# A change to a kernel

A Trainium2 kernel in Tile for eight cores. Each change is traced through the code before it is run; then its result is given, and at the end why.

## The inputs

From the reference program:

~~~python
kernel_name = 'mk_flamingo_gated_d1_seqx_r4_1fc376'
~~~

The reference program's inputs, by name, type and shape, before any split over the cores:

~~~text
x: bfloat16 [16, 128, 1024]
ctx_4096: bfloat16 [16, 128, 1024]
mask_1x1xSxS2_ff0: bfloat16 [1, 1, 128, 128]
g_xattn: bfloat16 [1]
g_ffn: bfloat16 [1]
L0_xattn_q_proj_w: bfloat16 [4096, 1024]
L0_xattn_k_proj_w: bfloat16 [1024, 1024]
L0_xattn_v_proj_w: bfloat16 [1024, 1024]
L0_xattn_o_proj_w: bfloat16 [1024, 4096]
L0_xattn_q_norm_w: bfloat16 [128]
L0_xattn_k_norm_w: bfloat16 [128]
L0_ffn_A: bfloat16 [64, 16, 1024]
L0_ffn_B: bfloat16 [64, 1024, 16]
L0_ffn_Wr: bfloat16 [64, 1024]
~~~

## The kernel

This version passes the check below.

~~~python
from contextlib import ExitStack
from concourse import mybir
from concourse.masks import make_identity
BF = mybir.dt.bfloat16
F32 = mybir.dt.float32
ACT = mybir.ActivationFunctionType
ALU = mybir.AluOpType
X = mybir.AxisListType.X
P = 128
D = 1024
NB = 2
TOK = 256
KVH = 8
REP = 4
HD = 128
NE = 64
RANK = 16
EPS = 1e-5
def input_shard_spec():
    c = ("core_a", "core_b", "hbm")
    return {"x": (c, None, None), "ctx_4096": (c, None, None)}
def kernel(tc, ins, outs):
    nc = tc.nc
    x = ins["x"]
    ctx = ins["ctx_4096"]
    mask = ins["mask_1x1xSxS2_ff0"]
    wq = ins["L0_xattn_q_proj_w"]
    wk = ins["L0_xattn_k_proj_w"]
    wv = ins["L0_xattn_v_proj_w"]
    wo = ins["L0_xattn_o_proj_w"]
    wa = ins["L0_ffn_A"]
    wb = ins["L0_ffn_B"]
    wr = ins["L0_ffn_Wr"]
    out = outs[0]
    with ExitStack() as es:
        const = es.enter_context(tc.sbuf_pool(name="const", bufs=1))
        wk2 = es.enter_context(tc.sbuf_pool(name="wk2", bufs=2))
        wes = es.enter_context(ExitStack())
        wopool = wes.enter_context(tc.sbuf_pool(name="wopool", bufs=8))
        res = es.enter_context(ExitStack())
        wpool = res.enter_context(tc.sbuf_pool(name="wpool", bufs=4, side="right"))
        ps = es.enter_context(tc.psum_pool(name="ps", bufs=1))
        ident = const.tile([P, P], BF, name="ident")
        make_identity(nc, ident[:])
        ones = const.tile([P, 1], BF, name="ones")
        nc.vector.memset(ones[:], 1.0)
        ctxT = wk2.tile([P, 8, TOK], BF, name="ch", bufs=1)
        nc.sync.dma_start_transpose(ctxT[:], ctx[:, :, :].rearrange("b t d -> (b t) d"))
        def wchunk(src, pool=wpool):
            t = pool.tile([P, 4096], BF, name="w")
            rows, cols = src.shape
            v = t[:].rearrange("p (c r) -> p c r", r=rows)
            nc.sync.dma_start_transpose(v, src)
            return v
        wkT = [wchunk(wk[h * 512:(h + 1) * 512, :]) for h in range(2)]
        g2 = const.tile([P, 2], BF, name="g2")
        nc.gpsimd.dma_start(g2[:, 0:1], ins["g_xattn"][:].partition_broadcast(P))
        nc.gpsimd.dma_start(g2[:, 1:2], ins["g_ffn"][:].partition_broadcast(P))
        nw = const.tile([P, 2], BF, name="nw")
        nc.gpsimd.dma_start(nw[:, 0:1], ins["L0_xattn_q_norm_w"][:].rearrange("(p o) -> p o", o=1))
        nc.gpsimd.dma_start(nw[:, 1:2], ins["L0_xattn_k_norm_w"][:].rearrange("(p o) -> p o", o=1))
        xb = const.tile([P, NB, D], BF, name="xb")
        nc.gpsimd.dma_start(xb[:], x[:, :, :].rearrange("b t d -> t b d"))
        maskb = const.tile([P, P], BF, name="maskb")
        nc.gpsimd.dma_start(maskb[:], mask[:, :, :, :].rearrange("a b q k -> (a b q) k"))
        wvT = [wchunk(wv[h * 512:(h + 1) * 512, :]) for h in range(2)]
        th = const.tile([P, 2], F32, name="th")
        nc.scalar.activation(th[:], g2[:], ACT.Tanh)
        wqk = const.tile([P, 1], F32, name="wqk")
        nc.vector.tensor_tensor(wqk[:], nw[:, 0:1], nw[:, 1:2], ALU.mult)
        epsb = const.tile([P, 2], F32, name="epsb")
        nc.vector.memset(epsb[:, 0:1], EPS)
        nc.vector.memset(epsb[:, 1:2], EPS * HD)
        def rsqrt_into(dst, src, scale, eps_ap):
            nc.scalar.activation(dst, src, ACT.Ln, scale=scale, bias=eps_ap)
            nc.scalar.activation(dst, dst, ACT.Exp, scale=-0.5)
        kT = const.tile([P, NB, KVH, P], BF, name="kT")
        kn = wk2.tile([P, NB, D], BF, name="km", bufs=1)
        for h in range(2):
            for b in range(NB):
                pk = ps.tile([P, 4, HD], F32, name="acc", bufs=3)
                for i in range(8):
                    nc.tensor.matmul(pk[:].rearrange("p a b -> p (a b)"), lhsT=ctxT[:, i, b * P:(b + 1) * P],
                                     rhs=wkT[h][:, i, :], start=(i == 0), stop=(i == 7))
                sq = wk2.tile([P, 4, HD], F32, name="ksq")
                nc.scalar.activation(sq[:], pk[:], ACT.Square)
                ss = wk2.tile([P, 4], F32, name="kss")
                nc.vector.tensor_reduce(ss[:], sq[:], X, ALU.add)
                rk = wk2.tile([P, 4], F32, name="rk")
                rsqrt_into(rk[:], ss[:], 1.0 / HD, epsb[:, 0:1])
                nc.vector.tensor_tensor(
                    kn[:, b, h * 512:(h + 1) * 512].rearrange("p (a b) -> p a b", b=HD), pk[:],
                    rk[:].unsqueeze(2).to_broadcast([P, 4, HD]), ALU.mult)
        for b in range(NB):
            pt = ps.tile([P, D], BF, name="pt", bufs=1)
            for g in range(KVH):
                nc.tensor.transpose(pt[:, g * P:(g + 1) * P], kn[:, b, g * P:(g + 1) * P], ident[:])
            nc.vector.tensor_scalar(kT[:, b, :, :], pt[:].rearrange("p (g t) -> p g t", g=KVH), wqk[:], None, ALU.mult)
        v = const.tile([P, NB, D], BF, name="v")
        for h in range(2):
            for b in range(NB):
                pv = ps.tile([P, 512], F32, name="acc", bufs=3)
                for i in range(8):
                    nc.tensor.matmul(pv[:], lhsT=ctxT[:, i, b * P:(b + 1) * P], rhs=wvT[h][:, i, :],
                                     start=(i == 0), stop=(i == 7))
                nc.scalar.copy(v[:, b, h * 512:(h + 1) * 512], pv[:])
        def layernorm_T(src, dstT_b):
            st = wk2.tile([P, 2, 6], F32, name="st")
            for i in range(2):
                nc.vector.bn_stats(st[:, i, :], src[:, i * 512:(i + 1) * 512])
            mv = wk2.tile([P, 2], F32, name="mv")
            nc.vector.bn_aggr(mv[:], st[:])
            rs = wk2.tile([P, 1], F32, name="rs")
            rsqrt_into(rs[:], mv[:, 1:2], 1.0, epsb[:, 0:1])
            hn = wk2.tile([P, D], BF, name="hn")
            nc.vector.tensor_scalar(hn[:], src, mv[:, 0:1], rs[:], ALU.subtract, ALU.mult)
            pt = ps.tile([P, D], BF, name="pt", bufs=1)
            for i in range(8):
                nc.tensor.transpose(pt[:, i * P:(i + 1) * P], hn[:, i * P:(i + 1) * P], ident[:])
            nc.scalar.copy(dstT_b, pt[:].rearrange("p (i t) -> p i t", i=8))
        hT = const.tile([P, 8, TOK], BF, name="hT")
        for b in range(NB):
            layernorm_T(xb[:, b, :], hT[:, :, b * P:(b + 1) * P])
        aT = const.tile([P, KVH * REP, TOK], BF, name="aT")
        def qproj(g):
            w = wchunk(wq[g * 512:(g + 1) * 512, :])
            qT = wk2.tile([P, REP, TOK], BF, name="qT")
            q2 = wk2.tile([P, REP, TOK], BF, name="q2")
            for hp in range(2):
                pq = ps.tile([P, 2, TOK], F32, name="acc", bufs=3)
                for hh in range(2):
                    h = hp * 2 + hh
                    for i in range(8):
                        nc.tensor.matmul(pq[:, hh, :], lhsT=w[:, i, h * P:(h + 1) * P], rhs=hT[:, i, :],
                                         start=(i == 0), stop=(i == 7))
                nc.vector.tensor_copy(qT[:, hp * 2:hp * 2 + 2, :], pq[:])
                nc.scalar.activation(q2[:, hp * 2:hp * 2 + 2, :], pq[:], ACT.Square)
            pss = ps.tile([P, NB, REP], F32, name="ss", bufs=1)
            for b in range(NB):
                for h in range(REP):
                    nc.tensor.matmul(pss[:, b, h:h + 1], lhsT=q2[:, h, b * P:(b + 1) * P], rhs=ones[:],
                                     start=True, stop=True)
            rq = wk2.tile([P, NB, REP], F32, name="rq")
            rsqrt_into(rq[:], pss[:], 1.0, epsb[:, 1:2])
            return qT, rq
        def attn(g, qT, rq):
            for b in range(NB):
                sc = ps.tile([P, REP, P], F32, name="sc", bufs=2)
                for h in range(REP):
                    nc.tensor.matmul(sc[:, h, :], lhsT=qT[:, h, b * P:(b + 1) * P], rhs=kT[:, b, g, :],
                                     start=True, stop=True)
                s = wk2.tile([P, REP, P], F32, name="s")
                for h in range(REP):
                    nc.vector.scalar_tensor_tensor(s[:, h, :], sc[:, h, :], rq[:, b, h:h + 1], maskb[:],
                                                   ALU.mult, ALU.add)
                nm = wk2.tile([P, REP], F32, name="nm")
                nc.vector.tensor_reduce(nm[:], s[:], X, ALU.max, negate=True)
                e = wk2.tile([P, REP, P], BF, name="e")
                sm = wk2.tile([P, REP], F32, name="sm")
                for h in range(REP):
                    nc.scalar.activation(e[:, h, :], s[:, h, :], ACT.Exp, bias=nm[:, h:h + 1],
                                         accum_out=sm[:, h:h + 1])
                rc = wk2.tile([P, REP], F32, name="rc")
                nc.vector.reciprocal(rc[:], sm[:])
                pn = wk2.tile([P, REP, P], BF, name="pn")
                nc.vector.tensor_tensor(pn[:], e[:], rc[:].unsqueeze(2).to_broadcast([P, REP, P]), ALU.mult)
                pt = ps.tile([P, D], BF, name="pt", bufs=1)
                for h in range(REP):
                    nc.tensor.transpose(pt[:, h * P:(h + 1) * P], pn[:, h, :], ident[:])
                pT = wk2.tile([P, REP * P], BF, name="pT")
                nc.vector.tensor_copy(pT[:], pt[:, :REP * P])
                av = ps.tile([P, REP * P], F32, name="av", bufs=1)
                nc.tensor.matmul(av[:], lhsT=v[:, b, g * P:(g + 1) * P], rhs=pT[:], start=True, stop=True)
                nc.scalar.copy(aT[:, g * REP:(g + 1) * REP, b * P:(b + 1) * P],
                               av[:].rearrange("p (h t) -> p h t", h=REP))
        prev = qproj(0)
        for g in range(KVH):
            nxt = qproj(g + 1) if g + 1 < KVH else None
            attn(g, *prev)
            prev = nxt
        woT = [wchunk(wo[:, g * 512:(g + 1) * 512], wopool) for g in range(KVH)]
        waT = const.tile([P, 8, D], BF, name="waT")
        nc.sync.dma_start_transpose(waT[:], wa[:, :, :].rearrange("k r d -> (k r) d"))
        wrT = const.tile([P, 8, NE], BF, name="wrT")
        nc.sync.dma_start_transpose(wrT[:], wr[:, :])
        res.close()
        bpool = es.enter_context(tc.sbuf_pool(name="bpool", bufs=1, side="right", reuse_waits="tile"))
        bt = bpool.tile([P, 16 * D + 8], BF, name="bt")
        wbv = wb[:, :, :].rearrange("k d r -> k (d r)")
        nc.gpsimd.dma_start(bt[0::2, 8:8 + 16 * D], wbv)
        nc.gpsimd.dma_start(bt[1::2, 0:16 * D], wbv)
        x1 = const.tile([P, NB, D], F32, name="x1")
        h2T = wk2.tile([P, 8, TOK], BF, name="ch", bufs=1)
        for b in range(NB):
            po = [ps.tile([P, 512], F32, name="acc", bufs=3) for _ in range(2)]
            for c in range(KVH * REP):
                for h in range(2):
                    nc.tensor.matmul(po[h][:], lhsT=aT[:, c, b * P:(b + 1) * P],
                                     rhs=woT[c // 4][:, c % 4, h * 512:(h + 1) * 512],
                                     start=(c == 0), stop=(c == KVH * REP - 1))
            for h in range(2):
                sl = slice(h * 512, (h + 1) * 512)
                nc.vector.scalar_tensor_tensor(x1[:, b, sl], po[h][:], th[:, 0:1], xb[:, b, sl], ALU.mult, ALU.add)
            layernorm_T(x1[:, b, :], h2T[:, :, b * P:(b + 1) * P])
        mine = wk2.tile([P, NB, D], BF, name="km", bufs=1)
        for b in range(NB):
            pr = ps.tile([P, NE], F32, name="ss", bufs=1)
            for i in range(8):
                nc.tensor.matmul(pr[:], lhsT=h2T[:, i, b * P:(b + 1) * P], rhs=wrT[:, i, :], start=(i == 0), stop=(i == 7))
            s0 = wk2.tile([P, NE], F32, name="s0")
            nc.vector.tensor_copy(s0[:], pr[:])
            m1 = wk2.tile([P, 8], F32, name="m1")
            nc.vector.max(m1[:], s0[:])
            s1 = wk2.tile([P, NE], F32, name="s1")
            nc.vector.match_replace(s1[:], m1[:], s0[:], -3.0e38)
            m2 = wk2.tile([P, 8], F32, name="m2")
            nc.vector.max(m2[:], s1[:])
            s2 = wk2.tile([P, NE], F32, name="s2")
            nc.vector.match_replace(s2[:], m2[:], s1[:], -3.0e38)
            sel = wk2.tile([P, NE], F32, name="sel")
            nc.vector.tensor_tensor(sel[:], s2[:], s0[:], ALU.is_lt)
            nm1 = wk2.tile([P, 1], F32, name="nm1")
            nc.vector.tensor_scalar(nm1[:], m1[:, 0:1], -1.0, None, ALU.mult)
            eg = wk2.tile([P, NE], F32, name="eg")
            nc.scalar.activation(eg[:], s0[:], ACT.Exp, bias=nm1[:])
            gs = wk2.tile([P, NE], F32, name="gs")
            gsum = wk2.tile([P, 1], F32, name="gsum")
            nc.vector.scalar_tensor_tensor(gs[:], eg[:], 1.0, sel[:], ALU.mult, ALU.mult, accum_out=gsum[:])
            gd = wk2.tile([P, NE, 2], BF, name="gd")
            nc.vector.tensor_copy(gd[:], gs[:].unsqueeze(2).to_broadcast([P, NE, 2]))
            fs = wk2.tile([P, 1], F32, name="fs")
            nc.vector.reciprocal(fs[:], gsum[:])
            nc.vector.tensor_scalar(fs[:], fs[:], th[:, 1:2], 2.0, ALU.mult, ALU.mult)
            pg = ps.tile([P, D], BF, name="pt", bufs=1)
            nc.tensor.transpose(pg[:, 0:P], gd[:].rearrange("p k h -> p (k h)"), ident[:])
            gT = wk2.tile([P, P], BF, name="gT")
            nc.scalar.copy(gT[:], pg[:, 0:P])
            hg = wk2.tile([P, 8, P], BF, name="hg")
            for jp in range(2):
                ph = ps.tile([P, 4, P], F32, name="sc", bufs=2)
                for jj in range(4):
                    j = jp * 4 + jj
                    for i in range(8):
                        nc.tensor.matmul(ph[:, jj, :], lhsT=waT[:, i, j::8],
                                         rhs=h2T[:, i, b * P:(b + 1) * P], start=(i == 0), stop=(i == 7))
                nc.vector.tensor_tensor(hg[:, jp * 4:jp * 4 + 4, :], ph[:],
                                        gT[:].unsqueeze(1).to_broadcast([P, 4, P]), ALU.mult)
            for h in range(2):
                pb = ps.tile([P, 512], F32, name="acc", bufs=3)
                bv = bt[:, 8 + h * 512 * RANK - 0: 8 + (h + 1) * 512 * RANK].rearrange("p (d r) -> p d r", r=RANK)
                for j in range(8):
                    nc.tensor.matmul(pb[:], lhsT=hg[:, j, :], rhs=bv[:, :, j], start=(j == 0), stop=(j == 7))
                sl = slice(h * 512, (h + 1) * 512)
                nc.vector.scalar_tensor_tensor(mine[:, b, sl], pb[:], fs[:], x1[:, b, sl], ALU.mult, ALU.add)
        wes.close()
        late = es.enter_context(tc.sbuf_pool(name="late", bufs=1, reuse_waits="tile"))
        every = late.tile([P, 8, NB * D], BF, name="every")
        with tc.collective(replica_groups=[list(range(8))], shared_outs=[every[:]], sems=1) as cc:
            (recv,) = cc.sems
            inc = cc.remote_dma_broadcast_einops(every[:], mine[:].rearrange("p b d -> p (b d)"), remote_sem=recv,
                                                 repeat="R p f -> S p R f")
            cc.wait_inc(recv, inc, acquire=[every[:]])
        nc.sync.dma_start(out=out[:, :, :].rearrange("(r b) p d -> p r b d", b=NB),
                          in_=every[:].rearrange("p r (b d) -> p r b d", b=NB))
~~~

## The check

Each version is built for the chip and then run in the instruction-level simulator with its race detector on. The run must end, and the outputs must be finite and agree with the reference within bounds. A version can fail by a data race, a semaphore race, a deadlock, NaN or inf, wrong values, a read of memory that it has not written, or a refusal by the build. The simulator fills memory that was never written with NaN and refuses most reads of bytes that still belong to an earlier tile. Tile gives a tile its slot at its first write; tiles of one tag take their slots in the order in which the code first writes them, while other ready work may be reordered; a deadlock over slots is found when the kernel is built.

## Change 1, to the kernel above

~~~diff
--- before.py
+++ after.py
@@ -1,6 +1,7 @@
 from contextlib import ExitStack
 from concourse import mybir
 from concourse.masks import make_identity
+from concourse.replica_groups import get_cc_xor_peer_info
 BF = mybir.dt.bfloat16
 F32 = mybir.dt.float32
 ACT = mybir.ActivationFunctionType
@@ -44,6 +45,12 @@
         make_identity(nc, ident[:])
         ones = const.tile([P, 1], BF, name="ones")
         nc.vector.memset(ones[:], 1.0)
+        nc.scalar.preload_act_table_set("natural_log_exp_and_others")
+        warm = const.tile([P, 512], BF, name="warm")
+        nc.vector.memset(warm[:], 0.0)
+        for i in range(9):
+            pw = ps.tile([P, 512], F32, name="acc", bufs=3)
+            nc.tensor.matmul(pw[:], lhsT=warm[:, 0:P], rhs=warm[:], start=True, stop=True)
         ctxT = wk2.tile([P, 8, TOK], BF, name="ch", bufs=1)
         nc.sync.dma_start_transpose(ctxT[:], ctx[:, :, :].rearrange("b t d -> (b t) d"))
         def wchunk(src, pool=wpool):
@@ -52,7 +59,7 @@
             v = t[:].rearrange("p (c r) -> p c r", r=rows)
             nc.sync.dma_start_transpose(v, src)
             return v
-        wkT = [wchunk(wk[h * 512:(h + 1) * 512, :]) for h in range(2)]
+        wkT = [wchunk(wk[h * 512:(h + 1) * 512, :], wopool) for h in range(2)]
         g2 = const.tile([P, 2], BF, name="g2")
         nc.gpsimd.dma_start(g2[:, 0:1], ins["g_xattn"][:].partition_broadcast(P))
         nc.gpsimd.dma_start(g2[:, 1:2], ins["g_ffn"][:].partition_broadcast(P))
@@ -63,9 +70,26 @@
         nc.gpsimd.dma_start(xb[:], x[:, :, :].rearrange("b t d -> t b d"))
         maskb = const.tile([P, P], BF, name="maskb")
         nc.gpsimd.dma_start(maskb[:], mask[:, :, :, :].rearrange("a b q k -> (a b q) k"))
-        wvT = [wchunk(wv[h * 512:(h + 1) * 512, :]) for h in range(2)]
+        wvT = [wchunk(wv[h * 512:(h + 1) * 512, :], wopool) for h in range(2)]
+        wqT = [wchunk(wq[g * 512:(g + 1) * 512, :]) for g in range(4)]
+        woT = [wchunk(wo[:, g * 512:(g + 1) * 512], wopool) for g in range(2)]
+        waT = const.tile([P, 8, D], BF, name="waT")
+        wrT = const.tile([P, 8, NE], BF, name="wrT")
+        def more_loads(g):
+            if g + 4 < KVH:
+                wqT.append(wchunk(wq[(g + 4) * 512:(g + 5) * 512, :]))
+                for o in {0: (2, 3, 4), 1: (5, 6, 7)}.get(g, ()):
+                    woT.append(wchunk(wo[:, o * 512:(o + 1) * 512], wopool))
+                if g == 2:
+                    nc.sync.dma_start_transpose(waT[:], wa[:, :, :].rearrange("k r d -> (k r) d"))
+                if g == 3:
+                    nc.sync.dma_start_transpose(wrT[:], wr[:, :])
         th = const.tile([P, 2], F32, name="th")
-        nc.scalar.activation(th[:], g2[:], ACT.Tanh)
+        nc.vector.tensor_scalar(th[:], g2[:], 20.0, -20.0, ALU.min, ALU.max)
+        nc.scalar.activation(th[:], th[:], ACT.Exp, scale=2.0)
+        nc.vector.tensor_scalar(th[:], th[:], 1.0, None, ALU.add)
+        nc.vector.reciprocal(th[:], th[:])
+        nc.vector.tensor_scalar(th[:], th[:], -2.0, 1.0, ALU.mult, ALU.add)
         wqk = const.tile([P, 1], F32, name="wqk")
         nc.vector.tensor_tensor(wqk[:], nw[:, 0:1], nw[:, 1:2], ALU.mult)
         epsb = const.tile([P, 2], F32, name="epsb")
@@ -123,7 +147,7 @@
             layernorm_T(xb[:, b, :], hT[:, :, b * P:(b + 1) * P])
         aT = const.tile([P, KVH * REP, TOK], BF, name="aT")
         def qproj(g):
-            w = wchunk(wq[g * 512:(g + 1) * 512, :])
+            w = wqT[g]
             qT = wk2.tile([P, REP, TOK], BF, name="qT")
             q2 = wk2.tile([P, REP, TOK], BF, name="q2")
             for hp in range(2):
@@ -175,14 +199,10 @@
                                av[:].rearrange("p (h t) -> p h t", h=REP))
         prev = qproj(0)
         for g in range(KVH):
+            more_loads(g)
             nxt = qproj(g + 1) if g + 1 < KVH else None
             attn(g, *prev)
             prev = nxt
-        woT = [wchunk(wo[:, g * 512:(g + 1) * 512], wopool) for g in range(KVH)]
-        waT = const.tile([P, 8, D], BF, name="waT")
-        nc.sync.dma_start_transpose(waT[:], wa[:, :, :].rearrange("k r d -> (k r) d"))
-        wrT = const.tile([P, 8, NE], BF, name="wrT")
-        nc.sync.dma_start_transpose(wrT[:], wr[:, :])
         res.close()
         bpool = es.enter_context(tc.sbuf_pool(name="bpool", bufs=1, side="right", reuse_waits="tile"))
         bt = bpool.tile([P, 16 * D + 8], BF, name="bt")
@@ -202,8 +222,12 @@
                 sl = slice(h * 512, (h + 1) * 512)
                 nc.vector.scalar_tensor_tensor(x1[:, b, sl], po[h][:], th[:, 0:1], xb[:, b, sl], ALU.mult, ALU.add)
             layernorm_T(x1[:, b, :], h2T[:, :, b * P:(b + 1) * P])
+        wes.close()
+        late = es.enter_context(tc.sbuf_pool(name="late", bufs=1, reuse_waits="tile"))
+        every = [late.tile([P, 8, 512], BF, name=f"every{k}") for k in range(4)]
         mine = wk2.tile([P, NB, D], BF, name="km", bufs=1)
-        for b in range(NB):
+        cc = es.enter_context(tc.collective(replica_groups=[list(range(8))], shared_outs=[e[:] for e in every], sems=4))
+        def ffn_a(b):
             pr = ps.tile([P, NE], F32, name="ss", bufs=1)
             for i in range(8):
                 nc.tensor.matmul(pr[:], lhsT=h2T[:, i, b * P:(b + 1) * P], rhs=wrT[:, i, :], start=(i == 0), stop=(i == 7))
@@ -231,11 +255,7 @@
             fs = wk2.tile([P, 1], F32, name="fs")
             nc.vector.reciprocal(fs[:], gsum[:])
             nc.vector.tensor_scalar(fs[:], fs[:], th[:, 1:2], 2.0, ALU.mult, ALU.mult)
-            pg = ps.tile([P, D], BF, name="pt", bufs=1)
-            nc.tensor.transpose(pg[:, 0:P], gd[:].rearrange("p k h -> p (k h)"), ident[:])
-            gT = wk2.tile([P, P], BF, name="gT")
-            nc.scalar.copy(gT[:], pg[:, 0:P])
-            hg = wk2.tile([P, 8, P], BF, name="hg")
+            phs = []
             for jp in range(2):
                 ph = ps.tile([P, 4, P], F32, name="sc", bufs=2)
                 for jj in range(4):
@@ -243,22 +263,40 @@
                     for i in range(8):
                         nc.tensor.matmul(ph[:, jj, :], lhsT=waT[:, i, j::8],
                                          rhs=h2T[:, i, b * P:(b + 1) * P], start=(i == 0), stop=(i == 7))
-                nc.vector.tensor_tensor(hg[:, jp * 4:jp * 4 + 4, :], ph[:],
+                phs.append(ph)
+            pg = ps.tile([P, D], BF, name="pt", bufs=1)
+            nc.tensor.transpose(pg[:, 0:P], gd[:].rearrange("p k h -> p (k h)"), ident[:])
+            gT = wk2.tile([P, P], BF, name="gT")
+            nc.scalar.copy(gT[:], pg[:, 0:P])
+            hg = wk2.tile([P, 8, P], BF, name="hg")
+            for jp in range(2):
+                nc.vector.tensor_tensor(hg[:, jp * 4:jp * 4 + 4, :], phs[jp][:],
                                         gT[:].unsqueeze(1).to_broadcast([P, 4, P]), ALU.mult)
+            return hg, fs
+        def ffn_b(b, h, hg, fs):
+            pb = ps.tile([P, 512], F32, name="acc", bufs=3)
+            bv = bt[:, 8 + h * 512 * RANK: 8 + (h + 1) * 512 * RANK].rearrange("p (d r) -> p d r", r=RANK)
+            for j in range(8):
+                nc.tensor.matmul(pb[:], lhsT=hg[:, j, :], rhs=bv[:, :, j], start=(j == 0), stop=(j == 7))
+            sl = slice(h * 512, (h + 1) * 512)
+            nc.vector.scalar_tensor_tensor(mine[:, b, sl], pb[:], fs[:], x1[:, b, sl], ALU.mult, ALU.add)
+            k = b * 2 + h
+            for arm in tc.SwitchCoreId([mybir.EngineType.Pool], n=512):
+                base = arm.logical - arm.logical % 8
+                peers = [get_cc_xor_peer_info(base + r, r, node_id_4=arm.node_id_4) for r in range(1, 8)]
+                r = arm.logical % 8
+                if r:
+                    to = peers[r - 1]
+                    cc.remote_dma(every[k][:, r, :], mine[:, b, sl], remote_sem=cc.sems[k], pid=to.peer_pid,
+                                  routing_id=to.peer_routing_id, dma_engine_mask=to.peer_dma_mask)
+                else:
+                    cc.wait_entry_barrier(synchronizes=[e[:] for e in every])
+                    cc.wait_inc(cc.sems[k], sum(bin(q.peer_dma_mask).count("1") for q in peers), acquire=[every[k][:]])
+            ov = out[:, :, :].rearrange("(r b) p d -> p r b d", b=NB)
+            nc.sync.dma_start(out=ov[:, 0, b, sl], in_=mine[:, b, sl])
+            nc.sync.dma_start(out=ov[:, 1:8, b, sl], in_=every[k][:, 1:8, :])
+        f0 = ffn_a(0)
+        f1 = ffn_a(1)
+        for b, f in ((0, f0), (1, f1)):
             for h in range(2):
-                pb = ps.tile([P, 512], F32, name="acc", bufs=3)
-                bv = bt[:, 8 + h * 512 * RANK - 0: 8 + (h + 1) * 512 * RANK].rearrange("p (d r) -> p d r", r=RANK)
-                for j in range(8):
-                    nc.tensor.matmul(pb[:], lhsT=hg[:, j, :], rhs=bv[:, :, j], start=(j == 0), stop=(j == 7))
-                sl = slice(h * 512, (h + 1) * 512)
-                nc.vector.scalar_tensor_tensor(mine[:, b, sl], pb[:], fs[:], x1[:, b, sl], ALU.mult, ALU.add)
-        wes.close()
-        late = es.enter_context(tc.sbuf_pool(name="late", bufs=1, reuse_waits="tile"))
-        every = late.tile([P, 8, NB * D], BF, name="every")
-        with tc.collective(replica_groups=[list(range(8))], shared_outs=[every[:]], sems=1) as cc:
-            (recv,) = cc.sems
-            inc = cc.remote_dma_broadcast_einops(every[:], mine[:].rearrange("p b d -> p (b d)"), remote_sem=recv,
-                                                 repeat="R p f -> S p R f")
-            cc.wait_inc(recv, inc, acquire=[every[:]])
-        nc.sync.dma_start(out=out[:, :, :].rearrange("(r b) p d -> p r b d", b=NB),
-                          in_=every[:].rearrange("p r (b d) -> p r b d", b=NB))
+                ffn_b(b, h, *f)
~~~

### Trace

1. The diff, hunk by hunk.
- Import: adds `get_cc_xor_peer_info`.
- Start: adds an activation table preload, `warm` (const, 1024 B per partition) and nine matmuls into tag `acc` (3 banks).
- `wkT` and `wvT` move from `wpool` (4 slots) to `wopool` (8 slots, 8 KiB each).
- `wqT` for g 0..3, `woT` for 0..1 and `more_loads` are new; `waT` and `wrT` are created earlier.
- `th`: Tanh becomes clamp, Exp, add, reciprocal and affine.
- `qproj` reads `wqT[g]`; the main loop calls `more_loads(g)`; the late loads go.
- `wes.close()` and `late` move before the FFN; `every` becomes four `[P, 8, 512]` tiles; the collective gets four semaphores and stays open in `es`.
- The FFN splits into `ffn_a` and `ffn_b`; in `ffn_a` both `ph` tiles precede `pg`.
- The broadcast becomes a `SwitchCoreId` on Pool with `remote_dma` or waits; output goes out in eight DMAs.

2. Warm-up. `nc.vector.memset(warm[:], 0.0)` writes all 512 columns before the matmul reads `warm[:, 0:P]` and `warm[:]`. The output is 512 fp32, one 2 KiB bank. Trips 0, 1, 2 take three slots, trip 3 reuses slot 0, and trip 8 uses slot 2. No tile has a reader, so each release depends on its matmul alone. Each later `pk` group begins with `start=(i == 0)`, which by the Trainium skill's PSUM page clears the written bits, so the zeros do not enter K. Banks: acc 3, pt 1, ss 1, sc 2, av 1, still 8.

3. Does `wopool` run into a slot cycle? First writes in order: wk0, wk1, wv0, wv1, wo0, wo1 fill slots 0..5. At g=0, wo2 and wo3 take slots 6 and 7, and wo4 needs wk0's. The readers of wk0 are the h=0 K matmuls, traced before the loop. At g=1, wo5, wo6 and wo7 need wk1, wv0 and wv1, whose readers are also earlier. In the end `woT` holds wo0..wo7 in order and all eight fit. It closes.

4. `wpool`: wq0..wq3 fill four slots. `more_loads(0)` loads wq4 over wq0; `prev = qproj(0)` came before it. At g=1, wq5 replaces wq1, read in `qproj(1)` during g=0. At g=3, wq7 replaces wq3, read in `qproj(3)` during g=2. `qproj(4)` at g=3 reads `wqT[4]`, appended at g=0. For g=4..7 `g + 4 < KVH` is false, so nothing more is loaded. The `waT` load at g=2 and the `wrT` load at g=3 sit inside the true branch and both run. All transposes stay on `nc.sync`, one stream.

5. `th`: with y = exp(2x), the lines give 1 - 2/(1+y), which is tanh(x). The clamp at 20 bounds y by e^40, finite in fp32. Exp and Ln share the named set; by the Trainium skill's ScalarE page that set has both and cheap functions such as copy are in every set. `th` is fully written from `g2` first. It closes.

6. Space. The growth is `warm`, 1024 B. The sum of large tiles: const about 60 KiB (aT 16, waT 16, x1 8, xb, kT, v and hT 4 each, rest about 3), wk2 about 40 KiB, wopool 64 KiB, right side about 33 KiB. That is about 197 KiB against about 208 KiB, not within 5 KiB. The four `every` tiles are 4 x 8192 B = 32 KiB, as before, inside wopool's former 64 KiB.

7. Does closing `wes` early endanger `woT`? Its last readers are the `po` matmuls for b=1, traced before `wes.close()`. `bt` uses the right side. With `reuse_waits="tile"` the new tiles wait on the earlier users of those bytes. What a remote writer must respect is step 11.

8. `ffn_a`: two `ph` tiles take both `sc` slots, then `pg` takes `pt`, and the multiplies release `sc`. `ffn_a(1)` takes the slots after that. Tags `hg` and `fs` have two slots each, exactly the two results alive in `f0` and `f1`. `pg[:, 0:P]` is read only where written. No cycle.

9. `ffn_b`: `pb` uses three acc slots over four calls, each read before its reuse. `mine` takes the `km` slot after `kn`, last read by the K transposes. k = b*2+h runs 0, 1, 2, 3, matching four tiles and four semaphores. `mine[:, b, sl]` is 512 columns, equal to `every[k][:, r, :]`.

10. Who sends to whom? In an arm, `peers` entry r-1 is the XOR peer of core base+r at distance r, which is base+(r^r) = base+0. With r = 1, core 1 sends to core 0; with r = 4, core 4 sends to core 0; with r = 7, core 7 sends to core 0. Each writes row r of core 0's `every[k]`. The comprehension's `r` is local, and `r = arm.logical % 8` follows it. For r = 0 the arm waits for the sum of the peers' mask bits. So this is a gather into core 0, where the previous code broadcast to every core.

11. Ordering at core 0: one semaphore per k, so increments from different k do not mix. The seven senders' masks are summed over the same `peers`; whether each mask bit gives one increment is not printed. The barrier wait stands only in the r = 0 arm; what `remote_dma` waits for itself on a sender is not printed either. Neither point can be settled from these lines.

12. Who writes `every[k]` on cores 1..7? The only writes are `cc.remote_dma(every[k][:, r, :], ...)`, all aimed at the peer base+0. The r ≠ 0 arm has no `wait_inc` and no acquire. No memset exists. Yet the following line is outside the switch and runs on every core: `nc.sync.dma_start(out=ov[:, 1:8, b, sl], in_=every[k][:, 1:8, :])`. On core 1 at k=0 it reads rows 1..7, 7 x 512 elements per partition, that no instruction of any core has put there. The bytes belonged to `wopool` weight tiles. The same holds at k=1, 2 and 3 on all seven cores.

13. Could that read be harmless? If only core 0's output were compared, the wrong contents in the other cores' `out` would not show, and `ov[:, 0, b, sl]` receiving core r's own block there would not either. The comparison rule per core is not printed. But the check also refuses most reads of bytes still belonging to an earlier tile or never written, independently of whether the output is compared. Core 0 itself is consistent: row 0 from `mine`, rows 1..7 after the wait.

14. Weighing. Loads, slots, banks, arithmetic and the split FFN close. The certain defect is the unconditional read of `every[k][:, 1:8, :]` on seven cores that never receive anything. It is met on every schedule, at k=0. The forecast is a read of memory never written as this tile or still holding an earlier tile's data; the remaining chance of a pass rests on those cores' reads and outputs not being examined.

Verdict before the run: it reads memory that it has not written, or goes out of bounds (chance of passing: 36 in 100).

### Result

The version read memory that it had not written, or went out of bounds.

~~~text
concourse.bass_interp.WorkerFailure: Worker process crashed during simulation: 5 (exit code 1), 7 (exit code 1), 8 (exit code 1)
Worker 5 raised RuntimeError: Attempt to read data for sbuf tensor every0_1494 (id: 211) accessed memory that's potentially conflicting with
- w_413 (line 57, id: 60)
(The other workers' errors are in this exception's `raised`, and on stderr.)
~~~

## Trying a fix

Step 12 found this fault. Worker 5 reads `every0_1494` (id 211), the tile of k=0, over bytes of `w_413` (line 57, id 60), a `wchunk` weight tile. Every core reads the tile, so every core must receive; sending to all also mends row 0 and k=1..3.

~~~diff
--- before.py
+++ after.py
@@ -282,18 +282,9 @@
             nc.vector.scalar_tensor_tensor(mine[:, b, sl], pb[:], fs[:], x1[:, b, sl], ALU.mult, ALU.add)
             k = b * 2 + h
-            for arm in tc.SwitchCoreId([mybir.EngineType.Pool], n=512):
-                base = arm.logical - arm.logical % 8
-                peers = [get_cc_xor_peer_info(base + r, r, node_id_4=arm.node_id_4) for r in range(1, 8)]
-                r = arm.logical % 8
-                if r:
-                    to = peers[r - 1]
-                    cc.remote_dma(every[k][:, r, :], mine[:, b, sl], remote_sem=cc.sems[k], pid=to.peer_pid,
-                                  routing_id=to.peer_routing_id, dma_engine_mask=to.peer_dma_mask)
-                else:
-                    cc.wait_entry_barrier(synchronizes=[e[:] for e in every])
-                    cc.wait_inc(cc.sems[k], sum(bin(q.peer_dma_mask).count("1") for q in peers), acquire=[every[k][:]])
+            inc = cc.remote_dma_broadcast_einops(every[k][:], mine[:, b, sl], remote_sem=cc.sems[k],
+                                                 repeat="R p f -> S p R f")
+            cc.wait_inc(cc.sems[k], inc, acquire=[every[k][:]])
             ov = out[:, :, :].rearrange("(r b) p d -> p r b d", b=NB)
-            nc.sync.dma_start(out=ov[:, 0, b, sl], in_=mine[:, b, sl])
-            nc.sync.dma_start(out=ov[:, 1:8, b, sl], in_=every[k][:, 1:8, :])
+            nc.sync.dma_start(out=ov[:, :, b, sl], in_=every[k][:])
         f0 = ffn_a(0)
         f1 = ffn_a(1)
~~~

Each broadcast fills all eight rows of `every[k]` on every core, and the output DMA waits for that count through `acquire`. Every semaphore serves one piece, so counts do not mix, and space is unchanged. The new risk is four broadcasts in one collective that was opened before the FFN, with slices of `mine` as sources. The call form is the one that passed, so a pass is likely, unless the crash hid a later fault. Chance of passing: 85 in 100.

The patched version passed the check.

The run confirms that `every[k]` can be read on every core once every core receives; it was not run on a chip. The patch cures the fault, but gives up the gather into core 0 and makes each core's own block wait for the piece's count. "so every core must receive" is too strong: keeping the read to core 0 would also end the refused read. The patch changes the send and the output DMAs together; neither change was tested alone.

## Why change 1 failed

The check's own rule decides: most reads of bytes that still belong to an earlier tile are refused, and this output DMA's read is one of them. A read after the join of a buffer that the wait names in `acquire=` waits for the largest count that any arm announced, and the join makes up the difference on the arms that announced less. On cores 1 to 7 the read of `every[k]` therefore goes ahead with no data sent to it, over bytes of `wopool` weight tiles, at k=0 of the one that the message names. Before the change, the broadcast and `acquire=[every[:]]` protected it.

On a chip those seven cores would store stale SBUF bytes into `out`; whether that spoils a result is not printed (not run).

The trace in hindsight. Step 12 decided it, and step 10's peer arithmetic supports it.

One statement is false. Step 10 says that for r = 0 "the arm waits for the sum of the peers' mask bits": `cc.wait_inc` only announces that count and holds nothing in the arm, and it is core 0's later read of `every[k]`, named in `acquire=`, that waits. The forecast does not rest on it.

Step 6's sum is a rough estimate, though the build reached simulation, so space sufficed. Step 11's doubts about mask increments and the senders' barrier stay open, because the patched version removes those lines. Step 13's doubt about which outputs are compared stays open too: the patched version gives every core all eight rows.

To carry over. When a broadcast becomes a gather into one core, check for every read of the receive buffer that each core which runs it has had those bytes written, by a peer or by itself, and that the read waits for that write. A count that the join makes up brings no bytes.
